# Relational graph attention, linear attention mix, and top-two expert layer

A Trainium2 kernel in raw Bass, and a series of changes to it. Each change is traced through the code, then its result is given.

The passing kernel normalises 3125 node rows in 25 tiles of 128, forms per-relation node rows and attention scores, adds a linear-attention mix, sums the softmax-weighted edge rows, and sends each node to two of eight experts. PE does the products and transposes into eight PSUM banks, DVE and ACT evacuate them into one shared SBUF arena, the sync queue moves plain rows and Pool does the indirect gathers and scatters. Loops over tiles and over 26 groups of 16 edge blocks mostly run as rings of two, four or five slots. Counting semaphores order the engines: many receive starting counts that stand for free slots, and `Chain` orders DVE against its own earlier instructions.

## The inputs

The reference program's inputs, by name, type and shape:

~~~text
x: float32 [3125, 256]
src: int32 [50000]
dst: int32 [50000]
edge_type_8: int32 [50000]
L0_gnn_W: float32 [8, 256, 256]
L0_gnn_attn_src: float32 [8, 32]
L0_gnn_attn_dst: float32 [8, 32]
L0_mix_Wq: float32 [256, 256]
L0_mix_Wkv: float32 [512, 256]
L0_mix_Wproj: float32 [256, 256]
L0_mix_bproj: float32 [256]
L0_ffn_Wr: float32 [256, 8]
L0_ffn_br: float32 [8]
L0_ffn_ln_g: float32 [8, 256]
L0_ffn_ln_b: float32 [8, 256]
L0_ffn_W1: float32 [8, 256, 1024]
L0_ffn_b1: float32 [8, 1024]
L0_ffn_W2: float32 [8, 1024, 256]
L0_ffn_b2: float32 [8, 256]
~~~

## The kernel

This version passes the check below. Parts that the changes do not touch are left out, as marked.

~~~python
from contextlib import ExitStack
import numpy as np
import concourse.bass as bass
from concourse import mybir
F32 = mybir.dt.float32
BF16 = mybir.dt.bfloat16
I32 = mybir.dt.int32
U32 = mybir.dt.uint32
ALU = mybir.AluOpType
ACT = mybir.ActivationFunctionType
AX = mybir.AxisListType.X
ENG = mybir.EngineType
P = 128
N, E, D = 3125, 50000, 256
R, H, DH = 8, 8, 32
X, F, TOPK = 8, 1024, 2
KC = D // P
NT = -(-N // P)
NP = NT * P
LASTN = N - (NT - 1) * P
TE = -(-E // P)
LASTE = E - (TE - 1) * P
TC = -(-TE // P)
CH = P // H
G = 16
IT = -(-(TE - 1 + NT) // G) * G
NG = IT // G
RING = 5
J = IT // CH
L = J * P
XR = NP + P
FT = (N * TOPK - X) // P + X
FT += -FT % 4
XW = D + 4
FC = F // P
LN_EPS = 1e-5
assert NG == NT + 1 and IT % CH == 0 and NG % 2 == 0 and NT % 2 == 1 and FT % 4 == 0
WORDS = 51200
class Chain:
    def __init__(self, eng, sem):
        self.eng, self.sem, self.base, self.k, self.per = eng, sem, 0, 0, 0
    def __call__(self, ins):
        self.k += 1
        ins.then_inc(self.sem, 1)
        return ins
    def settle(self, back=0):
        self.eng.wait_ge(self.sem, self.base + self.k - back)
    def enter(self, turn, per):
        if self.k and isinstance(self.base, int) and not self.per:
            self.base, self.k = self.base + self.k, 0
        self.start, self.per = self.base, per
        self.base, self.k = self.start + turn * per, 0
    def leave(self, turns):
        assert self.k == self.per, (self.k, self.per)
        self.base, self.k, self.per = self.start + turns * self.per, 0, 0
def gps_layer(nc, x, src, dst, etype, w_rel, w_rel_t, attn, wmix_t, wp_t, bproj,
              wr, br, ln_g, ln_b, w1, b1, w2, b2, out):
    dl_d = nc.dram_tensor("local_destinations", [IT, P], BF16, kind="Internal").ap()
    s_tab = nc.dram_tensor("source_scores", [NP * R, H], F32, kind="Internal").ap()
    h_tab = nc.dram_tensor("node_rows", [NP * R, D], F32, kind="Internal").ap()
    bias_d = nc.dram_tensor("expert_bias", [X, F], F32, kind="Internal").ap()
    x_rows = nc.dram_tensor("expert_rows", [X * XR + P, XW], F32, kind="Internal").ap()
    ctx = ExitStack()
    with ctx:
        def sb(name, shape, dt=F32):
            return ctx.enter_context(nc.sbuf_tensor(name, shape, dt))
        def sem(name):
            return ctx.enter_context(nc.semaphore(name))
        arena = sb("arena", [P, WORDS])
        def at(lo, *shape, dt=F32):
            n = int(np.prod(shape))
            view = arena[:, lo:lo + (n // 2 if dt == BF16 else n)]
            if dt != F32:
                view = view.bitcast(dt)
            names = "abcd"[:len(shape)]
            if len(shape) > 1:
                view = view.rearrange(f"p ({' '.join(names)}) -> p {' '.join(names)}",
                                      **dict(zip(names[1:], shape[1:])))
            return view
        A0 = NT * D
        ACC = A0 + X * KC * F
        QT = ACC + NT * D
# ... lines 83 to 91 left out
        xs_ring = at(A0 + 12800, 2, KC, P)
        s_dtab = at(A0 + 14592, NT, R * H)
        wrel_sb = at(QT, R, KC, D)
        h_out = at(ACC, 2, R * D)
        kv_sb = at(ACC + 4096, 2, 2 * D)
        k_low = at(ACC + 5120, D)
        q_low = at(ACC + 5376, KC, P)
        q_high = at(ACC + 5632, KC, P)
        s_out = at(B0, NT, R * H)
        e_raw = at(B0 + 1600, 3, TC, P, dt=I32)
        e_f = at(B0 + 3136, 3, TC, P)
        spread = at(B0 + 4672, TC, IT)
        qr = at(B0 + 1600, 2, KC, P)
        q_inv = at(B0 + 2112, 2, KC, P)
# ... lines 106 to 173 left out
        psum = ctx.enter_context(nc.psum_tensor("psum", [P, 8, 512], F32))
# ... lines 175 to 189 left out
        xn_made = sem("xn_made")
        xt_made, xt_copied = sem("xt_made"), sem("xt_copied")
        stab_made, stab_copied = sem("stab_made"), sem("stab_copied")
        stab_stored = sem("stab_stored")
        xs_made = sem("xs_made")
        kv_made, kv_read, kv_ready, ctx_added = map(sem, ("kv_made", "kv_read", "kv_ready", "ctx_added"))
        q_made, q_read = sem("q_made"), sem("q_read")
        low_ready, exp_ready = sem("low_ready"), sem("exp_ready")
        h_made, h_copied = sem("h_made"), sem("h_copied")
        h_stored = [sem("h_stored0"), sem("h_stored1")]
        b1_in, b1_out, w1_scaled = sem("b1_in"), sem("b1_out"), sem("w1_scaled")
        w1_used, b1_added = sem("w1_used"), sem("b1_added")
        tr_made, tr_copied = sem("tr_made"), sem("tr_copied")
        shifted = sem("shifted")
        weights_made, idx_taken = sem("weights_made"), sem("idx_taken")
        s_src_in = [sem("s_src_in0"), sem("s_src_in1")]
        dlT_made, dlT_copied, dl_stored = map(sem, ("dlT_made", "dlT_copied", "dl_stored"))
        dl_in = [sem("dl_in0"), sem("dl_in1")]
        ohT_made, spread_made, spread_used = map(sem, ("ohT_made", "spread_made", "spread_used"))
        rows_in = [sem(f"rows_in{n}") for n in range(RING)]
        ohb_made, msg_made, sum_made, sum_added = map(sem, ("ohb_made", "msg_made", "sum_made", "sum_added"))
# ... lines 211 to 222 left out
        y_added = [sem("y_added0"), sem("y_added1")]
        def load_values(eng, row, hi):
            return nc.values_load_multi_w_load_instructions(
                row, engines=[eng], min_val=0, max_val=hi,
                skip_runtime_bounds_check_because="the program works these out itself, in range for any input",
            )[1]
        def pairs(eng, n, body):
            with eng.Fori(0, n // 2) as turn:
                body(2 * turn, 0)
                body(2 * turn + 1, 1)
            if n % 2:
                body(n - 1, 0)
        block = ctx.enter_context(nc.Block())
        @block.sync
        def _(sp):
# ... lines 238 to 248 left out
            sp.dma_start(wrt_sb, w_rel_t).then_inc(in_wt, 16)
            sp.dma_start(wmix_sb, wmix_t).then_inc(in_wt, 16)
            sp.dma_start(wp_sb, wp_t).then_inc(in_wt, 16)
            sp.dma_start(wr_sb, wr).then_inc(in_misc, 16)
# ... lines 253 to 261 left out
            def store_rows(j, par):
                sp.wait_ge(h_copied, 4 * j + 8)
                sp.dma_start(h_view[bass.ds(j, 1)].rearrange("a p w -> (a p) w"), h_out[:, par]).then_inc(h_stored[par], 16)
            pairs(sp, NT, store_rows)
            sp.wait_ge(ctx_added, NT + 2)
            sp.wait_ge(dl_stored, 16 * -(-IT // P))
            def load_dl(i, par):
                sp.wait_ge(ohT_made, i + 1)
                sp.dma_start(dl_b[:, par].rearrange("p k n -> p (k n)"),
                             dl_d[bass.ds(i * G, G), :].rearrange("(o k) n -> o (k n)", o=1).broadcast_to([P, G * P])
                             ).then_inc(dl_in[par], 16)
# ... lines 273 to 307 left out
        def _(pool):
# ... lines 309 to 330 left out
            pool.wait_ge(h_stored[1], 16 * (NT // 2 + 1))
            pool.wait_ge(ctx_added, NT + 2)
            def gather_rows(i, par):
                pool.wait_ge(idx_taken, i + 1)
                pool.sem_inc(pool_turn, 1)
                for k in range(G):
                    g.indirect_dma_start(out=ring[:, par, k, :], out_offset=None, in_=h_tab,
                                         in_offset=bass.IndirectOffsetOnAxis(ap=idx_r[:, par, k:k + 1], axis=0)
                                         ).then_inc(rows_in[par], 16)
            with pool.Fori(0, NG // RING) as turn:
                for n in range(RING):
                    if n == 1:
                        pool.wait_ge(mix_added, NT + 2)
                    if n == 3:
                        pool.wait_ge(spread_made, NG + 2)
                    gather_rows(RING * turn + n, n)
            for i in range(NG // RING * RING, NG):
# ... lines 348 to 351 left out
            for j in range(NT):
                n = P if j < NT - 1 else LASTN
                g.indirect_dma_start(out=x_rows, out_offset=bass.IndirectOffsetOnAxis(ap=s1_u[0:n, j:j + 1], axis=0),
                                     in_=xs[0:n, j, :], in_offset=None).then_inc(sent, 16)
            pool.wait_ge(send_ready, 2)
            for j in range(NT):
                n = P if j < NT - 1 else LASTN
                g.indirect_dma_start(out=x_rows, out_offset=bass.IndirectOffsetOnAxis(ap=s2_u[0:n, j:j + 1], axis=0),
                                     in_=xs[0:n, j, :], in_offset=None).then_inc(sent, 16)
            pool.wait_ge(out_init, 16 * (4 + X))
            with pool.Fori(0, FT // 2) as turn:
                for par in range(2):
                    pool.wait_ge(tile_done, 2 * turn + par + 5)
                    pool.sem_inc(pool_turn, 1)
                    g.indirect_dma_start(out=out, out_offset=bass.IndirectOffsetOnAxis(ap=tok_u[:, par:par + 1], axis=0),
                                         in_=y_out[:, par], in_offset=None, compute_op=ALU.add).then_inc(y_added[par], 16)
                    pool.wait_ge(y_added[par], 16 * (turn + 1))
                    pool.sem_inc(y_free, 1)
        @block.vector
        def _(dve):
            step = Chain(dve, dve_step)
            v = nc.vector
            dve.sem_inc(stab_copied, 2)
            dve.sem_inc(kv_ready, 1)
            dve.sem_inc(q_read, 1)
            dve.sem_inc(y_free, 2)
            dve.sem_inc(spread_used, 2)
            dve.sem_inc(sum_added, 4)
            dve.sem_inc(mix_added, 2)
            dve.sem_inc(qr_made, 1)
            dve.sem_inc(tile_done, 4)
# ... lines 383 to 415 left out
            step.settle()
            v.tensor_scalar(lt[0:NT - 1, :], t_it[0:NT - 1, :], fcol, None, ALU.is_ge).then_inc(dve_to_pe, 1)
            dve.wait_ge(pe_to_dve, 3)
            step(v.tensor_copy(blk[:], psum[0:1, 1, 0:IT]))
# ... lines 420 to 439 left out
            def tile_of(t, j):
                return t[:, bass.ds(j, 1), :].rearrange("p a d -> p (a d)")
            def all_stats(to, t):
                with dve.Fori(0, NT // 5) as turn:
                    step.enter(turn, 5)
                    for n in range(5):
                        step(v.bn_stats(tile_of(to, 5 * turn + n), tile_of(t, 5 * turn + n)))
                    step.leave(NT // 5)
                step.settle()
# ... lines 449 to 451 left out
            dve.sem_inc(dve_to_act, 1)
            dve.wait_ge(act_to_dve, 1)
            step(v.reciprocal(stx[:, 2], stx[:, 1]))
            step.settle()
# ... lines 456 to 468 left out
            def normalise(j, par):
                dve.wait_ge(xt_made, j + 1)
                v.tensor_scalar(xn_ring[:, par], x_sb[:, bass.ds(j, 1), :].rearrange("p a d -> p (a d)"),
                                stx[:, 0, bass.ds(j, 1)], stx[:, 2, bass.ds(j, 1)],
                                ALU.subtract, ALU.mult).then_inc(xn_made, 1)
            def copy_stab(j, par):
                dve.wait_ge(stab_made, j + 3)
                step(v.tensor_copy(s_out[:, bass.ds(j, 1), :].rearrange("p a s -> p (a s)"), psum[:, par, 0:R * H]))
                v.tensor_copy(s_dtab[:, bass.ds(j, 1), :].rearrange("p a s -> p (a s)"),
                              psum[:, par, R * H:2 * R * H]).then_inc(stab_copied, 1)
# ... lines 479 to 491 left out
            dve.wait_ge(in_misc, 16 * 3)
            dve.wait_ge(xt_made, NT + 2)
            step(v.tensor_copy(bdm.rearrange("p (h d) -> p h d", d=DH), hmask[:, 0, 0:P // DH].unsqueeze(2).broadcast_to([P, P // DH, DH])))
            step.settle()
# ... lines 496 to 505 left out
                if n < 2:
                    step(v.tensor_tensor(s_rest, left, s_parts[:, :, n, :], ALU.subtract))
                    step.settle()
                left = s_rest
            def kv_q(j, par):
                dve.wait_ge(kv_made, j + 1)
                step.settle()
                step(v.tensor_scalar(k_low, psum[:, 4, 0:D], 0.0, None, ALU.min))
                dve.wait_ge(q_made, j + 1)
                v.tensor_scalar(q_low, psum[:, 5, 0:D].rearrange("p (a n) -> p a n", a=KC), 0.0, None, ALU.min).then_inc(low_ready, 1)
                dve.wait_ge(ctx_added, j + 1)
                step(v.tensor_copy(kv_sb[:, par, D:2 * D], psum[:, 4, D:2 * D]))
                dve.wait_ge(exp_ready, j + 1)
                step.settle()
                v.scalar_tensor_tensor(out=kv_sb[:, par, 0:D], in0=psum[:, 4, 0:D], scalar=0.0, in1=k_low,
                                       op0=ALU.max, op1=ALU.add).then_inc(kv_ready, 1)
                step(v.scalar_tensor_tensor(out=qT[:, :, bass.ds(j * P, P)], in0=psum[:, 5, 0:D].rearrange("p (a n) -> p a n", a=KC),
                                            scalar=0.0, in1=q_low, op0=ALU.max, op1=ALU.add))
                step.settle()
                dve.sem_inc(q_read, 1)
                step(v.tensor_tensor(tile_of(x_sb, j), tile_of(x_sb, j), misc[:, 0:D], ALU.add))
            with dve.Fori(0, NT // 2) as turn:
                step.enter(turn, 8)
                kv_q(2 * turn, 0)
                kv_q(2 * turn + 1, 1)
                step.leave(NT // 2)
            kv_q(NT - 1, 0)
            dve.wait_ge(ctx_added, NT + 2)
            for a in range(KC):
                step(v.tensor_tensor(ctxT[:, a], psum[:, 6, a * P:(a + 1) * P], bdm, ALU.mult))
# ... lines 536 to 542 left out
            def divide_q(j, par):
                dve.wait_ge(den_made, j + 1)
                dve.wait_ge(mix_made, j + 1)
                step(v.tensor_scalar(q_inv[:, par], psum[:, 2 + par, 0:D].rearrange("p (a n) -> p a n", a=KC), 1e-6, None, ALU.max))
                step.settle()
                step(v.reciprocal(q_inv[:, par], q_inv[:, par]))
                step.settle()
                v.tensor_tensor(qr[:, par], qT[:, :, bass.ds(j * P, P)], q_inv[:, par], ALU.mult).then_inc(qr_made, 1)
            def add_mix(j, par):
                xj = tile_of(x_sb, j)
                dve.wait_ge(mix_made, j + 3)
                v.tensor_tensor(xj, xj, psum[:, par, 0:D], ALU.add).then_inc(mix_added, 1)
            def one_hot(i, par, turn):
                dve.wait_ge(dl_in[par], 16 * (turn + 1))
                dve.wait_ge(spread_made, i + 1)
                v.tensor_scalar(ohT[:, par], dl_b[:, par], pcol[:, 0:1], None, ALU.is_equal).then_inc(ohT_made, 1)
            def pick_relation(i, par):
                dve.wait_ge(spread_made, i + 3)
                step.settle()
                step(v.tensor_tensor(tmp_s.rearrange("p k (r h) -> p k r h", r=R),
# ... lines 563 to 592 left out
            dve.sem_inc(dve_to_pe, 1)
            def ask_pe(n):
                step.settle()
                dve.sem_inc(dve_to_pe, 1)
                dve.wait_ge(pe_to_dve, n)
            NB = -(-J // 4)
            for b in range(NB):
                dve.wait_ge(tr_copied, b + 1)
                part = score[:, 4 * b * P:min(4 * b + 4, J) * P]
                step(v.scalar_tensor_tensor(out=part, in0=part, scalar=0.2, in1=part, op0=ALU.mult, op1=ALU.max))
            for b in range(NB):
                dve.wait_ge(tr_copied, NB + b + 1)
                lo, hi = max(4 * b * P, 1), min(4 * b + 4, J) * P
                step(v.tensor_tensor(keep[:, lo:hi], sc2[:, lo:hi], sc2[:, lo - 1:hi - 1], ALU.is_equal))
            ask_pe(6)
            step(v.tensor_reduce(carry[:, 0:1], ident.rearrange("p (h c) -> p c h", h=H)[:, 0, :], AX, ALU.add))
            step(v.tensor_tensor(keep[:, 0:1], sc2[:, 0:1], psum[:, 0, 0:1], ALU.is_equal))
            step.settle()
            step(v.tensor_scalar(carry[:, 0:1], carry[:, 0:1], -1.0, 1.0, ALU.mult, ALU.add))
            step.settle()
# ... lines 613 to 624 left out
            def scan(out_, data, op, back, answer):
                flip = slice(None, None, -1) if back else slice(None)
                kp = keep[:, 1:L + 1] if back else keep[:, 0:L]
                args = kp[:, flip], data[:, flip]
                step(v.tensor_tensor_scan(out_[:, flip], *args, 0.0, ALU.mult, op))
                step.settle()
                end = 0 if back else L - 1
                step(v.tensor_copy(carry[:, 0:1], out_[:, end:end + 1]))
                ask_pe(answer)
                step(v.tensor_copy(rows[0:1, 2, 0:P], psum[0:1, 3, 0:P]))
                step.settle()
                to = rows[0:1, 3, 0:P] if back else rows[0:1, 3, 1:P + 1]
                edge = rows[0:1, 3, P:P + 1] if back else rows[0:1, 3, 0:1]
                step(v.memset(edge, 0.0))
                step(v.tensor_tensor_scan(to[:, flip], rows[0:1, 1 if back else 0, 0:P][:, flip],
                                          rows[0:1, 2, 0:P][:, flip], 0.0, ALU.mult, op))
                ask_pe(answer + 1)
                step(v.tensor_copy(carry[:, 3:4], psum[:, 4, 0:1]))
                step.settle()
                step(v.tensor_tensor_scan(out_[:, flip], *args, carry[:, 3:4], ALU.mult, op))
                step.settle()
            dve.wait_ge(tr_copied, 2 * NB)
            scan(sc1, score, ALU.max, False, 9)
            scan(sc2, sc1, ALU.max, True, 11)
            for b in range(NB):
                part = slice(4 * b * P, min(4 * b + 4, J) * P)
                v.tensor_tensor(score[:, part], score[:, part], sc2[:, part], ALU.subtract).then_inc(shifted, 1)
            dve.wait_ge(act_to_dve, 2)
            scan(sc1, score, ALU.add, False, 13)
            scan(sc2, sc1, ALU.max, True, 15)
            step(v.tensor_scalar(sc2, sc2, 1e-12, None, ALU.add))
            step.settle()
            for b in range(NB):
                part = slice(4 * b * P, min(4 * b + 4, J) * P)
                step(v.reciprocal(sc2[:, part], sc2[:, part]))
                step.settle()
                v.tensor_tensor(score[:, part], score[:, part], sc2[:, part], ALU.mult).then_inc(weights_made, 1)
            dve.wait_ge(tr_copied, 3 * NB)
            step.settle()
            dve.sem_inc(acc_free, 1)
            def one_hot_b(i, q):
                step(v.tensor_tensor(oh_b[:, 4 * q:4 * q + 4], dl[:, bass.ds(i * G + 4 * q, 4)].unsqueeze(2).broadcast_to([P, 4, P]),
                                     iota_r[:].unsqueeze(1).broadcast_to([P, 4, P]), ALU.is_equal))
            def weigh(i, par, k):
                part = ring[:, par, k:k + 2].rearrange("p k (h d) -> p (k h) d", d=DH)
                wts = w_i.rearrange("p c j h -> p (c j h)")[:, bass.ds((i * G + k) * H, 2 * H)]
                return v.tensor_tensor(part, part, wts.unsqueeze(2).broadcast_to([P, 2 * H, DH]), ALU.mult)
            def add(blocks, k):
                a = tile_of(x_sb, blocks[k])
                return v.tensor_tensor(a, a, psum[:, k // 2, (k % 2) * D:(k % 2 + 1) * D], ALU.add)
            def quarter(i, par, turn, q, blocks):
                dve.wait_ge(sum_made, 4 * i + q + 17)
                if blocks:
# ... lines 678 to 691 left out
                if blocks:
                    step.settle()
                    add(blocks, 4 * q + 3).then_inc(sum_added, 1)
            def group(i, par, turn):
                blocks = load_values(ENG.DVE, blk[0:1, bass.ds((i - 1) * G, G)], NT - 1)
                for q in range(4):
                    quarter(i, par, turn, q, blocks)
# ... lines 699 to 708 left out
            for k in range(G):
                if k % 4 == 0:
                    dve.wait_ge(sum_made, 4 * (NG - 1) + k // 4 + 21)
                if k == 0:
                    dve.wait_ge(sum_added, 4 * (NG - 1) + 4)
                step(add(blocks, k))
                step.settle()
# ... lines 716 to 718 left out
            dve.sem_inc(dve_to_act, 1)
            dve.wait_ge(act_to_dve, 3)
            step(v.reciprocal(stx[:, 2], stx[:, 1]))
            step.settle()
            def norm_y(j, par):
                dve.wait_ge(yT_made, j + 1)
                dve.wait_ge(xs_copied, j + 1)
                v.tensor_scalar(y_ring[:, par], tile_of(x_sb, j), stx[:, 0, bass.ds(j, 1)], stx[:, 2, bass.ds(j, 1)],
                                ALU.subtract, ALU.mult).then_inc(yr_made, 1)
                dve.wait_ge(yr_made, j + 1)
                step(v.bn_stats(tile_of(stats_z, j), y_ring[:, par]))
# ... lines 730 to 737 left out
            dve.sem_inc(dve_to_act, 1)
            dve.wait_ge(act_to_dve, 4)
            step(v.reciprocal(stx[:, 2], stx[:, 1]))
            step.settle()
# ... lines 742 to 745 left out
            def by_x(t):
                return t.rearrange("p (t x) -> p t x", x=X)
            def over_x(t):
                return t.unsqueeze(2).broadcast_to([P, NT, X])
            def x_row(t):
                return t.unsqueeze(1).broadcast_to([P, NT, X])
# ... lines 752 to 760 left out
            dve.sem_inc(dve_to_act, 1)
            dve.wait_ge(act_to_dve, 5)
            step(v.tensor_reduce(sm, by_x(pr), AX, ALU.add))
            step.settle()
# ... lines 765 to 874 left out
            def add_shift(e):
                dve.wait_ge(w1_used, e + 1)
                dve.wait_ge(b1_in, 16 * (e + 1))
                lo = 0 if e % 2 == 0 else 6
                v.tensor_tensor(b1_row[0:1, :], b1_row[0:1, :], psum[0:1, lo:lo + 2, :].rearrange("p n f -> p (n f)"),
                                ALU.add).then_inc(b1_added, 1)
# ... lines 881 to 888 left out
            def copy_xT(i, par):
                dve.wait_ge(xgT_made, i + 1)
                v.tensor_copy(xgT[:, par], psum[:, 0, 0:D].rearrange("p (a n) -> p a n", a=KC)).then_inc(xgT_copied, 1)
            def add_b1(i, slot, turn):
                dve.wait_ge(xg_in[slot], 48 * (turn + 1))
                for n in range(2):
                    dve.wait_ge(f1_made, 2 * i + n + 1)
                    v.tensor_tensor(h_sb[:, slot % 2, n * 512:(n + 1) * 512], psum[:, 1 + n, :],
                                    bias_r[:, slot, n * 512:(n + 1) * 512], ALU.add).then_inc(h_pre, 1)
            def copy_hT(i, par):
                dve.wait_ge(hT_made, 2 * i + 1)
                v.tensor_copy(hT[:, par, 0:4], psum[:, 3].rearrange("p (c n) -> p c n", c=4)).then_inc(hT_copied, 1)
            def finish(i, slot):
                par = slot % 2
                dve.wait_ge(f2_made, i + 1)
                dve.wait_ge(y_free, i + 1)
                step(v.tensor_tensor(y_b2, psum[:, 5, 0:D], bias_r[:, slot, F:F + D], ALU.add))
                step(v.tensor_copy(tok_u[:, par:par + 1], xg[:, slot, D + 1:D + 2]))
                step.settle()
                v.tensor_scalar(y_out[:, par], y_b2, xg[:, slot, D:D + 1], None, ALU.mult).then_inc(tile_done, 1)
                dve.wait_ge(tile_done, i + 5)
            def turn_of_four(turn, more):
                for n in range(4):
                    copy_hT(4 * turn + n, n % 2)
                    if n < 2 or more:
                        copy_xT(4 * turn + n + 2, n % 2)
                    if n < 3 or more:
                        add_b1(4 * turn + n + 1, (n + 1) % 4, turn + (n + 1) // 4)
                    finish(4 * turn + n, n)
# ... lines 918 to 924 left out
            turn_of_four(FT // 4 - 1, False)
        @block.scalar
        def _(act):
            a_ = nc.scalar
            act.sem_inc(xt_copied, 2)
            act.sem_inc(h_copied, 4)
            for par in range(2):
                act.sem_inc(h_stored[par], 16)
            act.sem_inc(ohT_made, 2)
            act.sem_inc(yT_copied, 2)
            act.sem_inc(xs_copied, 2)
            def root(n):
                act.wait_ge(dve_to_act, n)
                a_.activation(stx[:, 1], stx[:, 1], ACT.Sqrt).then_inc(act_to_dve, 1)
            root(1)
            def copy_xt(j, par):
                act.wait_ge(xt_made, j + 3)
                act.wait_ge(stab_made, j + 1)
                src_ = psum[:, 6 + par, 0:D].rearrange("p (a n) -> p a n", a=KC)
                a_.copy(xs_ring[:, par], src_)
                a_.copy(xnT[:, :, bass.ds(j * P, P)], src_).then_inc(xt_copied, 1)
            pairs(act, NT, copy_xt)
            def copy_xs(j, par):
                act.wait_ge(ctx_added, j + 1)
                a_.copy(xs_ring[:, par], xnT[:, :, bass.ds(j * P, P)]).then_inc(xs_made, 1)
            act.wait_ge(stab_made, NT + 2)
            act.wait_ge(xt_copied, NT + 2)
            def evacuate(j, par, turn, more):
                if more:
                    copy_xs(j + 1, 1 - par)
                act.wait_ge(low_ready, j + 1)
                a_.activation(k_low, k_low, ACT.Exp)
                a_.activation(q_low, q_low, ACT.Exp).then_inc(exp_ready, 1)
                for n in range(4):
                    act.wait_ge(h_made, 4 * j + n + 1)
                    if n == 0:
                        act.wait_ge(h_stored[par], 16 * (turn + 1))
                    a_.copy(h_out[:, par, n * 512:(n + 1) * 512], psum[:, n, :]).then_inc(h_copied, 1)
            copy_xs(0, 0)
            with act.Fori(0, NT // 2) as turn:
                evacuate(2 * turn, 0, turn, True)
                evacuate(2 * turn + 1, 1, turn, True)
            evacuate(NT - 1, 0, NT // 2, False)
            def take_indices(i, par):
                act.wait_ge(sum_made, 4 * i + 4)
                a_.copy(idx_r[:, par], idx_i[:, bass.ds(i * G, G)]).then_inc(idx_taken, 1)
            for i in range(RING):
                take_indices(i, i)
            NB = -(-J // 4)
            n = 0
            for to in (score, sc2):
                for b in range(NB):
                    width = min(4, J - 4 * b) * P
                    act.wait_ge(tr_made, n + 1)
                    a_.copy(to[:, 4 * b * P:4 * b * P + width], psum[:, n % 8, 0:width]).then_inc(tr_copied, 1)
                    n += 1
            for b in range(NB):
                act.wait_ge(shifted, b + 1)
                part = score[:, 4 * b * P:min(4 * b + 4, J) * P]
                last = a_.activation(part, part, ACT.Exp)
            last.then_inc(act_to_dve, 1)
            for b in range(NB):
                w = min(4, J - 4 * b)
                act.wait_ge(tr_made, n + 1)
                for k in range(w):
                    ins = a_.copy(w_i[:, :, 4 * b + k, :].rearrange("p c h -> p h c"),
                                  psum[:, b % 8, k * P:(k + 1) * P].rearrange("p (h c) -> p h c", h=H))
                ins.then_inc(tr_copied, 1)
                n += 1
            with act.Fori(1, NG // RING) as turn:
                for n in range(RING):
                    take_indices(RING * turn + n, n)
            for i in range(NG // RING * RING, NG):
                take_indices(i, i % RING)
            root(2)
            def copy_y(j, par):
                act.wait_ge(yr_made, j + 1)
                a_.copy(xs[:, bass.ds(j, 1), 0:D].rearrange("p a d -> p (a d)"), y_ring[:, par]).then_inc(xs_copied, 1)
                act.wait_ge(yT_made, j + 3)
                a_.copy(yT[:, par], psum[:, 4 + par, 0:D].rearrange("p (a n) -> p a n", a=KC)).then_inc(yT_copied, 1)
            pairs(act, NT, copy_y)
            root(3)
            act.wait_ge(dve_to_act, 5)
            a_.activation(rt[0], rt[0], ACT.Exp).then_inc(act_to_dve, 1)
            with act.Fori(0, NT // 5) as turn:
                for n in range(5):
                    row = xs[:, bass.ds(5 * turn + n, 1), 0:D].rearrange("p a d -> p (a d)")
                    a_.activation(row, row, ACT.Identity, bias=stx[:, 3, bass.ds(5 * turn + n, 1)],
                                  scale=stx[:, 2, bass.ds(5 * turn + n, 1)]).then_inc(xs_normed, 1)
            act.wait_ge(ln_loaded, 32)
            for e in range(X):
                act.wait_ge(w1_used, e + 1)
                for c in range(KC):
                    a_.mul(w1_sb[:, e, c], w1_sb[:, e, c], ln_cols[:, 0, e, c:c + 1]).then_inc(w1_scaled, 1)
            def gelu(i, par):
                for n in range(2):
                    act.wait_ge(h_pre, 2 * i + n + 1)
                    half = h_sb[:, par, n * 512:(n + 1) * 512]
                    a_.activation(half, half, ACT.Gelu).then_inc(h_act, 1)
            def copy_hT(i, par):
                act.wait_ge(hT_made, 2 * i + 2)
                a_.copy(hT[:, par, 4:8], psum[:, 4].rearrange("p (c n) -> p c n", c=4)).then_inc(hT_copied, 1)
            gelu(0, 0)
            with act.Fori(0, FT // 2 - 1) as turn:
# ... lines 1029 to 1032 left out
            copy_hT(FT - 2, 0)
            gelu(FT - 1, 1)
            copy_hT(FT - 1, 1)
        @block.tensor
        def _(pe):
            t_ = nc.tensor
            for s_, n in ((xt_made, 2), (stab_made, 2), (ctx_added, 2), (spread_made, 2),
                          (sum_made, 4 * RING), (mix_made, 2), (yT_made, 2)):
                pe.sem_inc(s_, n)
            def mm(o, lhsT, rhs, first=True, last=True, **kw):
                return t_.matmul(o, lhsT, rhs, start=first, stop=last, **kw)
            pe.wait_ge(dve_to_pe, 1)
            pe.wait_ge(in_wrel, 16)
# ... lines 1046 to 1051 left out
            pe.wait_ge(dve_to_pe, 2)
            mm(psum[0:NT - 1, 0, 0:1], cnt[:, 0:NT - 1], ones[:, 0:1]).then_inc(pe_to_dve, 1)
            pe.wait_ge(dve_to_pe, 3)
            mm(psum[:, 1, 0:IT], ones[0:NT - 1, :], lt[0:NT - 1, :]).then_inc(pe_to_dve, 1)
            pe.wait_ge(dve_to_pe, 4)
            for n, bank in ((0, 2), (1, 3)):
# ... lines 1058 to 1062 left out
            def turn_x(j, par):
                pe.wait_ge(xn_made, j + 1)
                pe.wait_ge(xt_copied, j + 1)
                for a in range(KC):
                    last = t_.transpose(psum[:, 6 + par, a * P:(a + 1) * P], xn_ring[:, par, a * P:(a + 1) * P], ident)
                last.then_inc(xt_made, 1)
            def scores(j, par):
                pe.wait_ge(xt_copied, j + 3)
                pe.wait_ge(stab_copied, j + 1)
                for c in range(KC):
                    last = mm(psum[:, par, 0:2 * R * H], xs_ring[:, par, c], wa_sb[:, c], c == 0, c == KC - 1)
                last.then_inc(stab_made, 1)
            turn_x(0, 0)
            with pe.Fori(0, NT // 2) as turn:
# ... lines 1077 to 1087 left out
            pe.wait_ge(in_wt, 48)
            mm(psum[:, 6, :], zrow[0:1, 0:P], zrow[0:1, :], skip_group_check=True)
            def node_tile(j, par, rows_=P):
                pe.wait_ge(xs_made, j + 1)
                xt = xs_ring[:, par]
                pe.wait_ge(kv_ready, j + 1)
                pe.wait_ge(q_read, j + 1)
                for c in range(KC):
                    last = mm(psum[:, 4, :], xt[:, c], wmix_sb[:, c, 0:2 * D], c == 0, c == KC - 1)
                last.then_inc(kv_made, 1)
                for a in range(KC):
                    for c in range(KC):
                        last = mm(psum[:, 5, a * P:(a + 1) * P], wmix_sb[:, c, 2 * D + a * P:2 * D + (a + 1) * P], xt[:, c], c == 0, c == KC - 1)
                last.then_inc(q_made, 1)
                for n in range(4):
                    pe.wait_ge(h_copied, 4 * j + n + 1)
                    for c in range(KC):
                        last = mm(psum[:, n, :], xt[:, c], wrt_sb[:, c, n * 512:(n + 1) * 512], c == 0, c == KC - 1)
                    last.then_inc(h_made, 1)
                pe.wait_ge(kv_ready, j + 2)
                for a in range(KC):
                    k_a, v_a = kv_sb[0:rows_, par, a * P:(a + 1) * P], kv_sb[0:rows_, par, D + a * P:D + (a + 1) * P]
                    mm(psum[:, 6, a * P:(a + 1) * P], v_a, k_a, False, False, skip_group_check=True)
                    last = mm(psum[:, 6, D + a:D + a + 1], k_a, ones[0:rows_, 0:1], False, False, skip_group_check=True)
                last.then_inc(ctx_added, 1)
            with pe.Fori(0, NT // 2) as turn:
                node_tile(2 * turn, 0)
                node_tile(2 * turn + 1, 1)
            node_tile(NT - 1, 0, LASTN)
            pe.wait_ge(dve_to_pe, 6)
            for a in range(KC):
                last = mm(psum[:, 7, a * D:(a + 1) * D], ctxT[:, a], wp_sb[:, a])
            last.then_inc(pe_to_dve, 1)
            pe.wait_ge(dve_to_pe, 7)
            pe.wait_ge(h_copied, 4 * NT + 4)
            def denominators(j, par):
                if not isinstance(j, int):
                    pe.wait_ge(qr_made, j)
                for a in range(KC):
                    last = mm(psum[:, 2 + par, a * P:(a + 1) * P], kb_sb[:, a], qT[:, a, bass.ds(j * P, P)])
                last.then_inc(den_made, 1)
            def mix(j, par):
                pe.wait_ge(qr_made, j + 2)
                pe.wait_ge(mix_added, j + 1)
                for a in range(KC):
                    last = mm(psum[:, par, 0:D], qr[:, par, a], m_sb[:, a], a == 0, a == KC - 1)
                last.then_inc(mix_made, 1)
            def spread_scores(i, par, blocks):
                pe.wait_ge(ohT_made, i + 3)
                pe.wait_ge(spread_used, i + 1)
                for k in range(G):
                    for n in range(3):
                        last = mm(psum[:, 4 + 2 * par + k // 8, (k % 8) * 64:(k % 8 + 1) * 64], ohT[:, par, k],
                                  s_parts[:, bass.ds(blocks[k], 1), n, :].rearrange("p a s -> p (a s)"), n == 0, n == 2)
                last.then_inc(spread_made, 1)
            denominators(0, 0)
            with pe.Fori(0, NT // 2) as turn:
                blocks = load_values(ENG.PE, blk[0:1, bass.ds(2 * turn * G, 2 * G)], NT - 1)
                for par in range(2):
                    denominators(2 * turn + par + 1, 1 - par)
                    spread_scores(2 * turn + par, par, blocks[par * G:(par + 1) * G])
                    mix(2 * turn + par, par)
            blocks = load_values(ENG.PE, blk[0:1, (NG - 2) * G:NG * G], NT - 1)
            spread_scores(NG - 2, 0, blocks[0:G])
            mix(NT - 1, 0)
            spread_scores(NG - 1, 1, blocks[G:2 * G])
            NB = -(-J // 4)
            pe.wait_ge(dve_to_pe, 8)
            n = 0
            for table in (s_all, d_all):
                if n:
                    pe.wait_ge(dve_to_pe, 9)
                for b in range(NB):
                    if n >= 8:
                        pe.wait_ge(tr_copied, n - 7)
                    for k in range(min(4, J - 4 * b)):
                        last = t_.transpose(psum[:, n % 8, k * P:(k + 1) * P], table[:, :, :, 4 * b + k].rearrange("p h c -> p (h c)"), ident)
                    last.then_inc(tr_made, 1)
                    n += 1
            pe.wait_ge(dve_to_pe, 10)
            mm(psum[:, 0, 0:1], shift_up, sc2[:, L - 1:L]).then_inc(pe_to_dve, 1)
            pe.wait_ge(dve_to_pe, 11)
            mm(psum[:, 1, 0:1], shift_down, keep[:, 0:1]).then_inc(pe_to_dve, 1)
            pe.wait_ge(dve_to_pe, 12)
            mm(psum[0:1, 2, 0:P], carry[:, 1:2], ident)
            mm(psum[0:1, 2, P:2 * P], carry[:, 2:3], ident).then_inc(pe_to_dve, 1)
            asked = 12
            for back in (0, 1, 0, 1):
                pe.wait_ge(dve_to_pe, asked + 1)
                mm(psum[0:1, 3, 0:P], carry[:, 0:1], ident).then_inc(pe_to_dve, 1)
                pe.wait_ge(dve_to_pe, asked + 2)
                mm(psum[:, 4, 0:1], rows[0:1, 3, back:back + P], ones[0:1, 0:1]).then_inc(pe_to_dve, 1)
                asked += 2
            for b in range(NB):
# ... lines 1182 to 1184 left out
                last.then_inc(tr_made, 1)
            pe.wait_ge(tr_copied, 3 * NB)
            def sum_rows(i, par):
                for q in range(4):
                    pe.wait_ge(msg_made, 4 * i + q + 1)
                    pe.wait_ge(sum_added, 4 * i + q + 1)
                    for k in range(4 * q, 4 * q + 4):
                        last = mm(psum[:, k // 2, (k % 2) * D:(k % 2 + 1) * D], oh_b[:, k], ring[:, par, k])
                    last.then_inc(sum_made, 1)
# ... lines 1194 to 1198 left out
            def turn_y(j, par):
                pe.wait_ge(yr_made, j + 1)
                pe.wait_ge(yT_copied, j + 1)
                for a in range(KC):
                    last = t_.transpose(psum[:, 4 + par, a * P:(a + 1) * P], y_ring[:, par, a * P:(a + 1) * P], ident)
                last.then_inc(yT_made, 1)
            def logits(j, par):
                pe.wait_ge(yT_copied, j + 3)
                for c in range(KC):
                    last = mm(psum[:, 3, bass.ds(j * X, X)], yT[:, par, c], wr_sb[:, c], c == 0, c == KC - 1)
                return last
# ... lines 1210 to 1217 left out
            mm(psum[:, 4, 0:NT * X], upper, rt[4])
            mm(psum[:, 5, 0:NT * X], ones[:], rt[4]).then_inc(pe_to_dve, 1)
            pe.wait_ge(w1_loaded, 16 * X)
            pe.wait_ge(ln_loaded, 32)
# ... lines 1222 to 1232 left out
            def turn_rows(i, slot, turn):
                pe.wait_ge(xg_in[slot], 48 * (turn + 1))
                if not isinstance(i, int) or i:
                    pe.wait_ge(xgT_copied, i)
                for a in range(KC):
                    last = t_.transpose(psum[:, 0, a * P:(a + 1) * P], xg[:, slot, a * P:(a + 1) * P], ident)
                last.then_inc(xgT_made, 1)
# ... lines 1240 to 1248 left out
            def turn_hidden(i, par):
                for n in range(2):
                    pe.wait_ge(h_act, 2 * i + n + 1)
                    for c in range(4):
                        last = t_.transpose(psum[:, 3 + n, c * P:(c + 1) * P], h_sb[:, par, (4 * n + c) * P:(4 * n + c + 1) * P], ident)
                    last.then_inc(hT_made, 1)
            def project(i, par, e_reg):
                pe.wait_ge(hT_copied, 2 * i + 2)
                pe.wait_ge(tile_done, i + 4)
                for c in range(FC):
                    last = mm(psum[:, 5, 0:D], hT[:, par, c], w2_sb[:, bass.ds(e_reg, 1), c, :].rearrange("p a d -> p (a d)"), c == 0, c == FC - 1)
                last.then_inc(f2_made, 1)
# ... lines 1261 to 1277 left out
def kernel(x, src, dst, edge_type_8, L0_gnn_W, L0_gnn_attn_src, L0_gnn_attn_dst, L0_mix_Wq, L0_mix_Wkv,
# ... lines 1279 to 1282 left out
    def chunks(a):
        return a.reshape(-1, P, a.shape[-1]).transpose(1, 0, 2)
# ... lines 1285 to 1306 left out
    args = [nc.dram_tensor(k, a.shape, mybir.dt.from_np(a.dtype), kind="ExternalInput").ap() for k, a in arrays.items()]
    args.append(nc.dram_tensor("out", [N + P, D], F32, kind="ExternalOutput").ap())
# ... lines 1309 to 1312 left out
~~~

## The check

Each version is built for the chip and then run in the instruction-level simulator with its race detector on. The run must end, and the outputs must be finite and agree with the reference within bounds. A version can fail by a data race (a PSUM bank conflict among them), a semaphore race, a deadlock, NaN or inf, wrong values, a read of memory that it has not written, or a refusal by the build. The simulator fills memory that was never written with NaN and refuses most reads of bytes that still belong to an earlier tile.

## Change 1, to the kernel above

~~~diff
--- before.py
+++ after.py
@@ -95,8 +95,8 @@
         h_out = at(ACC, 2, R * D)
         kv_sb = at(ACC + 4096, 2, 2 * D)
         k_low = at(ACC + 5120, D)
-        q_low = at(ACC + 5376, KC, P)
-        q_high = at(ACC + 5632, KC, P)
+        q_low = at(ACC + 5376, D)
+        q_row = at(ACC + 5632, D)
         s_out = at(B0, NT, R * H)
         e_raw = at(B0 + 1600, 3, TC, P, dt=I32)
         e_f = at(B0 + 3136, 3, TC, P)
@@ -193,7 +193,7 @@
         stab_stored = sem("stab_stored")
         xs_made = sem("xs_made")
         kv_made, kv_read, kv_ready, ctx_added = map(sem, ("kv_made", "kv_read", "kv_ready", "ctx_added"))
-        q_made, q_read = sem("q_made"), sem("q_read")
+        q_made, q_ready, qT_made, qT_copied = map(sem, ("q_made", "q_ready", "qT_made", "qT_copied"))
         low_ready, exp_ready = sem("low_ready"), sem("exp_ready")
         h_made, h_copied = sem("h_made"), sem("h_copied")
         h_stored = [sem("h_stored0"), sem("h_stored1")]
@@ -373,7 +373,7 @@
             v = nc.vector
             dve.sem_inc(stab_copied, 2)
             dve.sem_inc(kv_ready, 1)
-            dve.sem_inc(q_read, 1)
+            dve.sem_inc(q_ready, 1)
             dve.sem_inc(y_free, 2)
             dve.sem_inc(spread_used, 2)
             dve.sem_inc(sum_added, 4)
@@ -509,23 +509,22 @@
                 left = s_rest
             def kv_q(j, par):
                 dve.wait_ge(kv_made, j + 1)
-                step.settle()
+                dve.wait_ge(q_ready, j + 1)
                 step(v.tensor_scalar(k_low, psum[:, 4, 0:D], 0.0, None, ALU.min))
                 dve.wait_ge(q_made, j + 1)
-                v.tensor_scalar(q_low, psum[:, 5, 0:D].rearrange("p (a n) -> p a n", a=KC), 0.0, None, ALU.min).then_inc(low_ready, 1)
+                v.tensor_scalar(q_low, psum[:, 5, 0:D], 0.0, None, ALU.min).then_inc(low_ready, 1)
                 dve.wait_ge(ctx_added, j + 1)
                 step(v.tensor_copy(kv_sb[:, par, D:2 * D], psum[:, 4, D:2 * D]))
                 dve.wait_ge(exp_ready, j + 1)
                 step.settle()
                 v.scalar_tensor_tensor(out=kv_sb[:, par, 0:D], in0=psum[:, 4, 0:D], scalar=0.0, in1=k_low,
                                        op0=ALU.max, op1=ALU.add).then_inc(kv_ready, 1)
-                step(v.scalar_tensor_tensor(out=qT[:, :, bass.ds(j * P, P)], in0=psum[:, 5, 0:D].rearrange("p (a n) -> p a n", a=KC),
-                                            scalar=0.0, in1=q_low, op0=ALU.max, op1=ALU.add))
-                step.settle()
-                dve.sem_inc(q_read, 1)
+                dve.wait_ge(qT_made, j + 1)
+                v.scalar_tensor_tensor(out=q_row, in0=psum[:, 5, 0:D], scalar=0.0, in1=q_low,
+                                       op0=ALU.max, op1=ALU.add).then_inc(q_ready, 1)
                 step(v.tensor_tensor(tile_of(x_sb, j), tile_of(x_sb, j), misc[:, 0:D], ALU.add))
             with dve.Fori(0, NT // 2) as turn:
-                step.enter(turn, 8)
+                step.enter(turn, 6)
                 kv_q(2 * turn, 0)
                 kv_q(2 * turn + 1, 1)
                 step.leave(NT // 2)
@@ -928,6 +927,7 @@
             a_ = nc.scalar
             act.sem_inc(xt_copied, 2)
             act.sem_inc(h_copied, 4)
+            act.sem_inc(qT_copied, 1)
             for par in range(2):
                 act.sem_inc(h_stored[par], 16)
             act.sem_inc(ohT_made, 2)
@@ -1091,13 +1091,12 @@
                 pe.wait_ge(xs_made, j + 1)
                 xt = xs_ring[:, par]
                 pe.wait_ge(kv_ready, j + 1)
-                pe.wait_ge(q_read, j + 1)
+                pe.wait_ge(q_ready, j + 1)
                 for c in range(KC):
                     last = mm(psum[:, 4, :], xt[:, c], wmix_sb[:, c, 0:2 * D], c == 0, c == KC - 1)
                 last.then_inc(kv_made, 1)
-                for a in range(KC):
-                    for c in range(KC):
-                        last = mm(psum[:, 5, a * P:(a + 1) * P], wmix_sb[:, c, 2 * D + a * P:2 * D + (a + 1) * P], xt[:, c], c == 0, c == KC - 1)
+                for c in range(KC):
+                    last = mm(psum[:, 5, 0:D], xt[:, c], wmix_sb[:, c, 2 * D:3 * D], c == 0, c == KC - 1)
                 last.then_inc(q_made, 1)
                 for n in range(4):
                     pe.wait_ge(h_copied, 4 * j + n + 1)
@@ -1110,16 +1109,23 @@
                     mm(psum[:, 6, a * P:(a + 1) * P], v_a, k_a, False, False, skip_group_check=True)
                     last = mm(psum[:, 6, D + a:D + a + 1], k_a, ones[0:rows_, 0:1], False, False, skip_group_check=True)
                 last.then_inc(ctx_added, 1)
+                pe.wait_ge(q_ready, j + 2)
+                pe.wait_ge(qT_copied, j + 1)
+                for a in range(KC):
+                    last = t_.transpose(psum[:, 7, a * P:(a + 1) * P], q_row[:, a * P:(a + 1) * P], ident)
+                last.then_inc(qT_made, 1)
             with pe.Fori(0, NT // 2) as turn:
                 node_tile(2 * turn, 0)
                 node_tile(2 * turn + 1, 1)
             node_tile(NT - 1, 0, LASTN)
             pe.wait_ge(dve_to_pe, 6)
+            pe.wait_ge(qT_copied, NT + 1)
             for a in range(KC):
                 last = mm(psum[:, 7, a * D:(a + 1) * D], ctxT[:, a], wp_sb[:, a])
             last.then_inc(pe_to_dve, 1)
             pe.wait_ge(dve_to_pe, 7)
             pe.wait_ge(h_copied, 4 * NT + 4)
+            pe.wait_ge(qT_copied, NT + 1)
             def denominators(j, par):
                 if not isinstance(j, int):
                     pe.wait_ge(qr_made, j)
@@ -1132,7 +1138,8 @@
                 for a in range(KC):
                     last = mm(psum[:, par, 0:D], qr[:, par, a], m_sb[:, a], a == 0, a == KC - 1)
                 last.then_inc(mix_made, 1)
-            def spread_scores(i, par, blocks):
+            def spread_scores(i, par):
+                blocks = load_values(ENG.PE, blk[0:1, bass.ds(i * G, G)], NT - 1)
                 pe.wait_ge(ohT_made, i + 3)
                 pe.wait_ge(spread_used, i + 1)
                 for k in range(G):
@@ -1142,15 +1149,13 @@
                 last.then_inc(spread_made, 1)
             denominators(0, 0)
             with pe.Fori(0, NT // 2) as turn:
-                blocks = load_values(ENG.PE, blk[0:1, bass.ds(2 * turn * G, 2 * G)], NT - 1)
                 for par in range(2):
                     denominators(2 * turn + par + 1, 1 - par)
-                    spread_scores(2 * turn + par, par, blocks[par * G:(par + 1) * G])
+                    spread_scores(2 * turn + par, par)
                     mix(2 * turn + par, par)
-            blocks = load_values(ENG.PE, blk[0:1, (NG - 2) * G:NG * G], NT - 1)
-            spread_scores(NG - 2, 0, blocks[0:G])
+            spread_scores(NG - 2, 0)
             mix(NT - 1, 0)
-            spread_scores(NG - 1, 1, blocks[G:2 * G])
+            spread_scores(NG - 1, 1)
             NB = -(-J // 4)
             pe.wait_ge(dve_to_pe, 8)
             n = 0
~~~

The query product is now formed row-wise into q_row, transposed by the PE into psum bank 7 under q_ready, qT_made and qT_copied, and spread_scores loads its own block numbers. Two things are to be checked: whether every wait on qT_made and qT_copied, the first tile's included, has increments that reach it, and whether qT is written for every tile before denominators and divide_q read it.

`qT_made` is a name this diff creates, so the diff holds all its uses. Its only increment is `last.then_inc(qT_made, 1)` on the PE transposes. The list of counts PE grants at its start names seven semaphores and not this one, so the count begins at 0. `q_ready` begins at 1 through `dve.sem_inc(q_ready, 1)`; its other increment rides on the DVE write of `q_row`.

In tile 0, DVE meets `dve.wait_ge(qT_made, j + 1)`, asking for 1, ahead of that write. PE passes its opening `q_ready` wait of 1 and stops at `pe.wait_ge(q_ready, j + 2)`, asking for 2, ahead of the transposes. The 2 needs the `q_row` write, the write needs `qT_made` at 1, and that needs the transposes. The circle is closed.

For `qT` there is a second fault. The diff removes DVE's write of it, `evacuate` stays unchanged, and `qT_copied` stays at its start of 1 against a wait for 26. Tile 0 asks only 1 of it, so the circle is met first.

Verdict: it deadlocks.

Result: the version deadlocked.

~~~text
DeadlockException: Deadlock detected!
simulate(): machine quiescent with 8 timeline(s) still parked — deadlock:
  Core 0: DVE waits for PE, PE waits for DVE.
  The program has branches, so an instruction said to be still to come may never run.
  Core 0: DVE is stuck at I-2505 (TensorScalarPtr, kernel.py:523): qT_made (Sem132) is 0 and must be >= 1. PE I-5983 (Matmult, kernel.py:1115) would add 1, but comes 2 instructions after I-5981, where PE is stuck; 2 more instructions would add to it.
  Core 0: PE is stuck at I-5981 (EventSemaphore, just before kernel.py:1115): q_ready (Sem131) is 1 and must be >= 2. DVE I-2505 (TensorScalarPtr, kernel.py:523) would add 1, but DVE is stuck at it; 2 more instructions would add to it.
[cut]
~~~

## Change 2, to the kernel above

~~~diff
--- before.py
+++ after.py
@@ -596,14 +596,10 @@
                 dve.sem_inc(dve_to_pe, 1)
                 dve.wait_ge(pe_to_dve, n)
             NB = -(-J // 4)
-            for b in range(NB):
-                dve.wait_ge(tr_copied, b + 1)
-                part = score[:, 4 * b * P:min(4 * b + 4, J) * P]
-                step(v.scalar_tensor_tensor(out=part, in0=part, scalar=0.2, in1=part, op0=ALU.mult, op1=ALU.max))
-            for b in range(NB):
-                dve.wait_ge(tr_copied, NB + b + 1)
-                lo, hi = max(4 * b * P, 1), min(4 * b + 4, J) * P
-                step(v.tensor_tensor(keep[:, lo:hi], sc2[:, lo:hi], sc2[:, lo - 1:hi - 1], ALU.is_equal))
+            dve.wait_ge(tr_copied, NB)
+            step(v.scalar_tensor_tensor(out=score, in0=score, scalar=0.2, in1=score, op0=ALU.mult, op1=ALU.max))
+            dve.wait_ge(tr_copied, 2 * NB)
+            step(v.tensor_tensor(keep[:, 1:L], sc2[:, 1:L], sc2[:, 0:L - 1], ALU.is_equal))
             ask_pe(6)
             step(v.tensor_reduce(carry[:, 0:1], ident.rearrange("p (h c) -> p c h", h=H)[:, 0, :], AX, ALU.add))
             step(v.tensor_tensor(keep[:, 0:1], sc2[:, 0:1], psum[:, 0, 0:1], ALU.is_equal))
~~~

The leaky-ReLU step on score and the neighbour comparison into keep each become one instruction over the full width instead of one per batch. Two things are to be checked: whether the waits on tr_copied for NB and 2 * NB cover every column of score and sc2 that the instructions read, and whether the single comparison writes the same columns of keep from the same neighbours as the batches did.

`J` is 26, so `NB` is 7 and `L` is 3328. ACT's first seven copies write `score` in pieces of 512 columns, the last 256 wide, and the next seven write `sc2` likewise; each ends in `.then_inc(tr_copied, 1)`. The Trainium skill (PSUM — Partial Sum Buffer) states that the ScalarE queue is strict FIFO, so a count of 7 stands for columns 0 to 3327 of `score`, and 14 for all of `sc2`. The two waits cover every column read. The batch loops also ended on the wait for 14 ahead of `ask_pe(6)`, so no other engine is kept waiting for a new count.

The batches wrote `keep` from `max(4 * b * P, 1)` to `min(4 * b + 4, J) * P`: 1 to 511, then on in 512s, and last 3072 to 3327. Together that is `keep[:, 1:L]`, each column c compared with c - 1, which `sc2[:, 1:L]` and `sc2[:, 0:L - 1]` pair identically. The leaky step is elementwise in place. Both instructions are counted by `step`, outside any `Fori`, and `ask_pe(6)` opens with `step.settle()`, so both are finished before they are used.

Verdict: it passes the check.

Result: the version passed the check.

## Change 3, on top of change 2

~~~diff
--- before.py
+++ after.py
@@ -200,7 +200,6 @@
         b1_in, b1_out, w1_scaled = sem("b1_in"), sem("b1_out"), sem("w1_scaled")
         w1_used, b1_added = sem("w1_used"), sem("b1_added")
         tr_made, tr_copied = sem("tr_made"), sem("tr_copied")
-        shifted = sem("shifted")
         weights_made, idx_taken = sem("weights_made"), sem("idx_taken")
         s_src_in = [sem("s_src_in0"), sem("s_src_in1")]
         dlT_made, dlT_copied, dl_stored = map(sem, ("dlT_made", "dlT_copied", "dl_stored"))
@@ -642,9 +641,9 @@
             dve.wait_ge(tr_copied, 2 * NB)
             scan(sc1, score, ALU.max, False, 9)
             scan(sc2, sc1, ALU.max, True, 11)
-            for b in range(NB):
-                part = slice(4 * b * P, min(4 * b + 4, J) * P)
-                v.tensor_tensor(score[:, part], score[:, part], sc2[:, part], ALU.subtract).then_inc(shifted, 1)
+            step(v.tensor_tensor(score, score, sc2, ALU.subtract))
+            step.settle()
+            dve.sem_inc(dve_to_act, 1)
             dve.wait_ge(act_to_dve, 2)
             scan(sc1, score, ALU.add, False, 13)
             scan(sc2, sc1, ALU.max, True, 15)
@@ -974,11 +973,8 @@
                     act.wait_ge(tr_made, n + 1)
                     a_.copy(to[:, 4 * b * P:4 * b * P + width], psum[:, n % 8, 0:width]).then_inc(tr_copied, 1)
                     n += 1
-            for b in range(NB):
-                act.wait_ge(shifted, b + 1)
-                part = score[:, 4 * b * P:min(4 * b + 4, J) * P]
-                last = a_.activation(part, part, ACT.Exp)
-            last.then_inc(act_to_dve, 1)
+            act.wait_ge(dve_to_act, 2)
+            a_.activation(score, score, ACT.Exp).then_inc(act_to_dve, 1)
             for b in range(NB):
                 w = min(4, J - 4 * b)
                 act.wait_ge(tr_made, n + 1)
@@ -992,15 +988,15 @@
                     take_indices(RING * turn + n, n)
             for i in range(NG // RING * RING, NG):
                 take_indices(i, i % RING)
-            root(2)
+            root(3)
             def copy_y(j, par):
                 act.wait_ge(yr_made, j + 1)
                 a_.copy(xs[:, bass.ds(j, 1), 0:D].rearrange("p a d -> p (a d)"), y_ring[:, par]).then_inc(xs_copied, 1)
                 act.wait_ge(yT_made, j + 3)
                 a_.copy(yT[:, par], psum[:, 4 + par, 0:D].rearrange("p (a n) -> p a n", a=KC)).then_inc(yT_copied, 1)
             pairs(act, NT, copy_y)
-            root(3)
-            act.wait_ge(dve_to_act, 5)
+            root(4)
+            act.wait_ge(dve_to_act, 6)
             a_.activation(rt[0], rt[0], ACT.Exp).then_inc(act_to_dve, 1)
             with act.Fori(0, NT // 5) as turn:
                 for n in range(5):
@@ -1128,7 +1124,8 @@
                 for a in range(KC):
                     last = mm(psum[:, par, 0:D], qr[:, par, a], m_sb[:, a], a == 0, a == KC - 1)
                 last.then_inc(mix_made, 1)
-            def spread_scores(i, par, blocks):
+            def spread_scores(i, par):
+                blocks = load_values(ENG.PE, blk[0:1, bass.ds(i * G, G)], NT - 1)
                 pe.wait_ge(ohT_made, i + 3)
                 pe.wait_ge(spread_used, i + 1)
                 for k in range(G):
@@ -1138,15 +1135,13 @@
                 last.then_inc(spread_made, 1)
             denominators(0, 0)
             with pe.Fori(0, NT // 2) as turn:
-                blocks = load_values(ENG.PE, blk[0:1, bass.ds(2 * turn * G, 2 * G)], NT - 1)
                 for par in range(2):
                     denominators(2 * turn + par + 1, 1 - par)
-                    spread_scores(2 * turn + par, par, blocks[par * G:(par + 1) * G])
+                    spread_scores(2 * turn + par, par)
                     mix(2 * turn + par, par)
-            blocks = load_values(ENG.PE, blk[0:1, (NG - 2) * G:NG * G], NT - 1)
-            spread_scores(NG - 2, 0, blocks[0:G])
+            spread_scores(NG - 2, 0)
             mix(NT - 1, 0)
-            spread_scores(NG - 1, 1, blocks[G:2 * G])
+            spread_scores(NG - 1, 1)
             NB = -(-J // 4)
             pe.wait_ge(dve_to_pe, 8)
             n = 0
~~~

The shift and Exp over score become single full-width instructions signalled through dve_to_act instead of shifted, later dve_to_act waits rise by one, and spread_scores loads its own block numbers. Two things are to be checked: whether each dve_to_act wait on ACT matches the DVE increment that follows the data it needs, and whether each spread_scores call loads the sixteen blk entries of its own group.

DVE's handover to `root(1)` brings `dve_to_act` to 1. The new increment makes it 2 and stands after `step.settle()`, which waits out the full-width subtraction. `act.wait_ge(dve_to_act, 2)` therefore gives the Exp a finished `score`, and the Exp raises `act_to_dve` to 2, which DVE awaits before `scan(sc1, score, ALU.add, False, 13)`. Every later DVE increment counts one higher: the one ahead of the wait for `act_to_dve` 3 gives 3, the next gives 4, and these are what `root(3)` and `root(4)` ask. The wait guarding the Exp of `rt[0]` goes from 5 to 6 for the same single extra increment. Each wait meets the increment it met in the version it starts from.

That version loaded 32 entries at `2 * turn * G` and gave call `par` the slice `[par * G:(par + 1) * G]`, that is entries from `(2 * turn + par) * G`. The call now loads 16 entries at `i * G` with i equal to `2 * turn + par`. The last two calls, 24 and 25, load 384 to 399 and 400 to 415, the end of `IT` = 416. The loads still follow PE's wait for `dve_to_pe` 7.

Verdict: it passes the check.

Result: the version passed the check.

## Change 4, on top of change 3

~~~diff
--- before.py
+++ after.py
@@ -988,7 +988,7 @@
                     take_indices(RING * turn + n, n)
             for i in range(NG // RING * RING, NG):
                 take_indices(i, i % RING)
-            root(3)
+            root(2)
             def copy_y(j, par):
                 act.wait_ge(yr_made, j + 1)
                 a_.copy(xs[:, bass.ds(j, 1), 0:D].rearrange("p a d -> p (a d)"), y_ring[:, par]).then_inc(xs_copied, 1)
~~~

The ACT wait before the square root that precedes copy_y asks dve_to_act for 2 instead of 3. Two things are to be checked: whether dve_to_act reaches 2 only after DVE has written the stx[:, 1] values that this root reads, and whether the act_to_dve count of 3 on which DVE starts its reciprocal still implies a square root of those values.

`dve_to_act` reaches 1 for `root(1)` and 2 after the `score` subtraction, and ACT has already waited for 2 before its Exp. `root(2)` therefore holds ACT for nothing. DVE hands over the statistics of the summed `x_sb` only with the third increment, the one ahead of `dve.wait_ge(act_to_dve, 3)`. ACT's last index copy, for i = 25, asks `sum_made` for 104; 20 were granted at the start, so it needs only 21 of 26 groups summed. The adds of groups 21 to 25 into `x_sb`, and the statistics after them, may still lie ahead when the root starts.

The root writes `stx[:, 1]` in place, and its completion shows only as `act_to_dve` reaching 3. DVE asks for 3 after it has written its new statistics into `stx[:, 1]`, so no wait orders that write against the Sqrt's write. This is a data race on `stx`. The early root also satisfies the 3, so `step(v.reciprocal(stx[:, 2], stx[:, 1]))` can invert values that no square root has touched, which would be wrong on a chip too.

Verdict: it fails with a data race.

Result: the version failed with a data race.

~~~text
RaceCondition: Single-core race (core 0)
WRITE(stx) without proper synchronization with prior op WRITE(stx) which is Activation instruction #294, but this WRITE is only synchronized with Activation instructions through #293.
Prior Instruction I-5564 : ACT Activation wait:S[dve_to_act]>=2 out=[dt.float32@stx_set+25:[[100, 128], [1, 25]]] in=[dt.float32@stx_set+25:[[100, 128], [1, 25]], 0, 1, 0] func=ActivationFunctionType.Sqrt  update:S[act_to_dve]++1
Current Instruction I-4795 : DVE TensorTensor out=[dt.float32@stx_set+25:[[100, 128], [1, 25]]] in=[dt.float32@arena_set+49322:[[51200, 128], [6, 25]], dt.float32@arena_set+49325:[[51200, 128], [6, 25]]] op=AluOpType.add  update:S[dve_step]++1
~~~

## Change 5, on top of change 3

~~~diff
--- before.py
+++ after.py
@@ -595,10 +595,14 @@
                 dve.sem_inc(dve_to_pe, 1)
                 dve.wait_ge(pe_to_dve, n)
             NB = -(-J // 4)
-            dve.wait_ge(tr_copied, NB)
-            step(v.scalar_tensor_tensor(out=score, in0=score, scalar=0.2, in1=score, op0=ALU.mult, op1=ALU.max))
-            dve.wait_ge(tr_copied, 2 * NB)
-            step(v.tensor_tensor(keep[:, 1:L], sc2[:, 1:L], sc2[:, 0:L - 1], ALU.is_equal))
+            for b in range(NB):
+                dve.wait_ge(tr_copied, b + 1)
+                part = score[:, 4 * b * P:min(4 * b + 4, J) * P]
+                step(v.scalar_tensor_tensor(out=part, in0=part, scalar=0.2, in1=part, op0=ALU.mult, op1=ALU.max))
+            for b in range(NB):
+                dve.wait_ge(tr_copied, NB + b + 1)
+                lo, hi = max(4 * b * P, 1), min(4 * b + 4, J) * P
+                step(v.tensor_tensor(keep[:, lo:hi], sc2[:, lo:hi], sc2[:, lo - 1:hi - 1], ALU.is_equal))
             ask_pe(6)
             step(v.tensor_reduce(carry[:, 0:1], ident.rearrange("p (h c) -> p c h", h=H)[:, 0, :], AX, ALU.add))
             step(v.tensor_tensor(keep[:, 0:1], sc2[:, 0:1], psum[:, 0, 0:1], ALU.is_equal))
@@ -988,15 +992,15 @@
                     take_indices(RING * turn + n, n)
             for i in range(NG // RING * RING, NG):
                 take_indices(i, i % RING)
-            root(3)
+            root(2)
             def copy_y(j, par):
                 act.wait_ge(yr_made, j + 1)
                 a_.copy(xs[:, bass.ds(j, 1), 0:D].rearrange("p a d -> p (a d)"), y_ring[:, par]).then_inc(xs_copied, 1)
                 act.wait_ge(yT_made, j + 3)
                 a_.copy(yT[:, par], psum[:, 4 + par, 0:D].rearrange("p (a n) -> p a n", a=KC)).then_inc(yT_copied, 1)
             pairs(act, NT, copy_y)
-            root(4)
-            act.wait_ge(dve_to_act, 6)
+            root(3)
+            act.wait_ge(dve_to_act, 5)
             a_.activation(rt[0], rt[0], ACT.Exp).then_inc(act_to_dve, 1)
             with act.Fori(0, NT // 5) as turn:
                 for n in range(5):
~~~

The score and keep instructions are split back into batches, and the last three dve_to_act waits on ACT drop by one, to 2, 3 and 5. Two things are to be checked: whether each batch's tr_copied wait covers the columns it reads, and whether those three counts, with the increment after the score subtraction included, are reached only after DVE has written the stx and rt values ACT reads.

Copy b of `score` brings `tr_copied` to b + 1 and copy b of `sc2` brings it to 8 + b, with `NB` = 7. The batches wait for exactly these counts, and column `lo - 1` lies in the preceding copy of ACT's strict FIFO queue, or for batch 0 in its own copy. The batched reads are covered.

On `dve_to_act`, `root(1)` takes 1 and the increment after the `score` subtraction makes 2, which ACT already consumed before its Exp. `root(2)` is thus free to run once the index copies end. The last of those asks `sum_made` for 104 with 20 granted, so five groups may still be unsummed. DVE offers the statistics of `x_sb` with increment 3. The Sqrt's in-place write of `stx[:, 1]` is signalled only by `act_to_dve` 3, which DVE awaits after writing its statistics there. The two writes are unordered, a data race on `stx`.

`root(3)` and the wait for 5 are likewise one increment early each, ahead of the increments that hand over the `y_ring` statistics and `rt[0]`. They stand behind `copy_y`, whose `yr_made` waits need DVE past this point, so the first root is met first.

Verdict: it fails with a data race.

Result: the version failed with a data race.

~~~text
RaceCondition: Single-core race (core 0)
WRITE(stx) without proper synchronization with prior op WRITE(stx) which is Activation instruction #294, but this WRITE is only synchronized with Activation instructions through #293.
Prior Instruction I-5588 : ACT Activation wait:S[dve_to_act]>=2 out=[dt.float32@stx_set+25:[[100, 128], [1, 25]]] in=[dt.float32@stx_set+25:[[100, 128], [1, 25]], 0, 1, 0] func=ActivationFunctionType.Sqrt  update:S[act_to_dve]++1
Current Instruction I-4819 : DVE TensorTensor out=[dt.float32@stx_set+25:[[100, 128], [1, 25]]] in=[dt.float32@arena_set+49322:[[51200, 128], [6, 25]], dt.float32@arena_set+49325:[[51200, 128], [6, 25]]] op=AluOpType.add  update:S[dve_step]++1
~~~
